# A change to a kernel

A Trainium2 kernel in raw Bass. Each change is traced through the code before it is run; then its result is given, and at the end why.

## The inputs

The reference program's inputs, by name, type and shape:

~~~text
x: float32 [12500, 64]
src: int32 [412500]
dst: int32 [412500]
edge_attr_4: float32 [412500, 4]
L0_gnn_weight: float32 [64, 64]
L1_gnn_Wm1: float32 [132, 64]
L1_gnn_bm1: float32 [64]
L1_gnn_gm1: float32 [64]
L1_gnn_betm1: float32 [64]
L1_gnn_Wm2: float32 [64, 64]
L1_gnn_bm2: float32 [64]
L1_gnn_gm2: float32 [64]
L1_gnn_betm2: float32 [64]
L1_gnn_Wu1: float32 [128, 64]
L1_gnn_bu1: float32 [64]
L1_gnn_gu1: float32 [64]
L1_gnn_betu1: float32 [64]
L1_gnn_Wu2: float32 [64, 64]
L1_gnn_bu2: float32 [64]
L1_gnn_gu2: float32 [64]
L1_gnn_betu2: float32 [64]
~~~

## The kernel

This version passes the check below. Parts that the changes do not touch are left out, as marked.

~~~python
from contextlib import ExitStack
import numpy as np
import concourse.bass as bass
from concourse import mybir
F32 = mybir.dt.float32
BF16 = mybir.dt.bfloat16
I32 = mybir.dt.int32
U16 = mybir.dt.uint16
ALU = mybir.AluOpType
ACT = mybir.ActivationFunctionType
AX = mybir.AxisListType.X
ds = bass.ds
P = 128
N, D, E = 12500, 64, 412500
NCH = -(-N // P)
NC = NCH + 1
NFAKE = NCH * P
NROW = NC * P
# ... lines 19 to 24 left out
REC = 8
TB = 16
NPAIRS = (E + NCH * (2 * P - 1 + 7)) // (2 * P) + 1
NBLK = -(-2 * NPAIRS // TB)
NBLK += NBLK % 2
NT = NBLK * TB
# ... lines 31 to 33 left out
ROW = 68
INVLAM, SQ, LAM, REAL = D, D + 1, D + 2, D + 3
NIT = 7
CPI = NCH // NIT
AGW = D + 1
EPS = 1e-5
BIG = 28900
# ... lines 41 to 43 left out
def build(nc, x, src, dst, attr, w0t, wm1, bm1, gm1, betm1, wm2, bm2, gm2, betm2,
          wu1, bu1, gu1, betu1, wu2, bu2, gu2, betu2, out):
    ctx = ExitStack()
    dram = lambda name, shape, dt: nc.dram_tensor(name, shape, dt, kind="Internal").ap()
    rec_d = dram("rec_d", ((NBLK + 2) * P * TB, REC), F32)
    ids_d = dram("ids_d", (TCOL * P,), I32)
    h0_d = dram("h0_d", (NROW, ROW), F32)
    rows_d = dram("rows_d", (NBLK + 2, P, TB * ROW), F32)
    slots_d = dram("slots_d", (NBLK, TB * P), BF16)
    b_d = dram("b_d", (NROW, D), F32)
# ... lines 54 to 57 left out
    with ctx:
# ... lines 59 to 61 left out
        def sem(name):
            s = nc.alloc_semaphore(name)
            phase_sems.append(s)
            return s
        def end_phase():
            nc.all_engine_barrier()
            nc.clear_and_free_semaphores(phase_sems)
            nc.all_engine_barrier()
            phase_sems.clear()
        X = sb("X", [P, NCH, D])
        HA = sb("HA", [P, NC * (D + AGW)])
        HB = HA[:, 0:NC * D]
        AG = HA[:, NC * D:NC * (D + AGW)]
# ... lines 75 to 78 left out
        ident = sb("ident", [P, P])
# ... lines 80 to 85 left out
        big = sb("big", [P, BIG])
        H3 = HB[:, 0:NCH * D].rearrange("p (c d) -> p c d", d=D)
        s_i, d_i = big[:, 0:COLS].bitcast(I32), big[:, COLS:2 * COLS].bitcast(I32)
        top = [0]
        def take(words, dt=F32):
            a = big[:, top[0]:top[0] + words]
            top[0] += words
            assert top[0] <= BIG, top[0]
            return a if dt == F32 else a.bitcast(dt)
        ps = ctx.enter_context(nc.psum_tensor("ps", [P, 4096], F32))
        passed = {e: nc.alloc_semaphore(f"passed_{e}") for e in ("v", "a", "p", "t", "s")}
        def hold(eng, who, s, value):
            eng.wait_ge(s, value)
            eng.sem_inc(passed[who], 1)
        def chain(eng, s, loop=False):
            k = [0]
            def link(ins):
                k[0] += 1
                ins.then_inc(s, 1)
                eng.wait_ge(s, k[0])
            def done():
                eng.wait_ge(s, k[0])
                eng.sem_inc(s, -k[0])
            return (link, done) if loop else (link, k)
# ... lines 110 to 120 left out
        with nc.Block() as block:
# ... lines 122 to 141 left out
            def _(v):
                v.memset(X[:, :, :], 0.0).then_inc(s_c, 1)
                v.memset(s_i[:, LASTE:COLS], NFAKE).then_inc(s_c, 1)
                v.memset(d_i[:, LASTE:COLS], N).then_inc(s_c, 1)
                v.wait_ge(s_p, 10)
                v.tensor_copy(iota_f[:, :], iota_i[:, :]).then_inc(s_c, 1)
                v.tensor_copy(iota_b[:, :], iota_i[:, :]).then_inc(s_c, 1)
                v.tensor_copy(ident_b[:, :], ident[:, :]).then_inc(s_c, 1)
                v.wait_ge(s_ip, 1)
                v.tensor_copy(iota_p[:, :], iota_pi[:, :]).then_inc(s_c, 1)
            @block.sync
            def _(sp):
                sp.wait_ge(s_c, 1)
                full = (NCH - 1) * P
                sp.dma_start(X[:, 0:NCH - 1, :], x[0:full, :].rearrange("(c p) d -> p c d", p=P)).then_inc(s_ld, 16)
                sp.dma_start(X[0:N - full, NCH - 1, :], x[full:N, :]).then_inc(s_ld, 16)
                sp.wait_ge(s_ld, 32)
# ... lines 159 to 188 left out
        end_phase()
        top[0] = 0
        top[0] = 2 * COLS
# ... lines 192 to 204 stand in the diff
        ta, tt, tv = [0], [0], [0]
        with nc.Block() as block:
            @block.sync
            def _(sp):
# ... lines 209 to 211 left out
                sp.wait_ge(s_w, 1)
                for h in range(2):
                    sp.dma_start(wblk[h * D:(h + 1) * D, h * D:(h + 1) * D], w0t).then_inc(s_st, 16)
                sp.wait_ge(s_v, 82)
                sp.dma_start(h0_d.rearrange("(c p) w -> p c w", p=P), ROWS).then_inc(s_st, 16)
# ... lines 217 to 219 left out
            def _(v):
                link, k = chain(v, s_v)
                v.memset(wblk, 0.0).then_inc(s_w, 1)
                link(v.memset(ROWS, 0.0))
                layernorm(v, link, XN, VA, TMP)
                v.wait_ge(s_a, 1)
                layernorm_end(v, link, VA, RT, T1)
                assert k[0] == 14
# ... lines 228 to 237 stand in the diff
                link(v.tensor_scalar(T2, T2, 1e-30, None, ALU.max))
                v.wait_ge(s_a, 3)
                refine(v, link, XN, T1, RC)
# ... lines 241 to 243 left out
                artanh_finish(v, link, RT, LP, LM, SE, T1, T2, AT)
                assert k[0] == 44, k
# ... lines 246 to 264 left out
                link(v.tensor_tensor(T1, T1, AT, ALU.mult))
                link(v.reciprocal(T2, T1))
                link(v.tensor_scalar(RC, padrow[:, :], -1.0, 1.0, ALU.mult, ALU.add))
                link(v.tensor_tensor(ROWS[:, 0:NCH, LAM], T1, RC, ALU.mult))
                link(v.tensor_tensor(ROWS[:, 0:NCH, INVLAM], T2, RC, ALU.mult))
                link(v.tensor_copy(ROWS[:, 0:NCH, REAL], RC))
                assert k[0] == 82, k
            @block.scalar
# ... lines 273 to 281 stand in the diff
                a.wait_ge(s_v, 29)
                a.activation(LP, RT, ACT.Ln, bias=1.0).then_inc(s_a, 1)
                a.activation(LM, RT, ACT.Ln, bias=1.0, scale=-1.0).then_inc(s_a, 1)
                a.wait_ge(s_v, 47)
                a.activation(T1, RC, ACT.Tanh).then_inc(s_a, 1)
                a.wait_ge(s_v, 55)
                a.activation(HN, T1, ACT.Sqrt).then_inc(s_a, 1)
                a.wait_ge(s_v, 60)
                a.activation(LP, RT, ACT.Ln, bias=1.0).then_inc(s_a, 1)
                a.activation(LM, RT, ACT.Ln, bias=1.0, scale=-1.0).then_inc(s_a, 1)
# ... lines 292 to 307 stand in the diff
        PC = HA[:, COLS + COLS // 2:3 * COLS].bitcast(BF16).rearrange("p (j c) -> p j c", c=3)
        J = 26
        NS = COLS // J
        L = 8
        NW = 4
        GJ = J // 2
        CH = 15
# ... lines 315 to 338 left out
        earlier = take(GJ * GJ // 2 + 1, BF16)[:, 0:GJ * GJ]
# ... lines 340 to 342 left out
        stage = [take(NW * L * REC) for _ in range(2)]
# ... lines 344 to 365 left out
        NHI, NLO = 13, 8
        assert NHI * NLO >= NC and COLS % NLO == 0
        PW = 496
# ... lines 369 to 371 left out
        LO = [big[:, late_at + COLS // 2 + b * (NLO * PW // 2):late_at + COLS // 2 + (b + 1) * (NLO * PW // 2)].bitcast(BF16)
              for b in range(2)]
        assert late_at + COLS // 2 + NLO * PW <= late_end
        HI = [HA[:, 3 * COLS // 2 + b * (NHI * PW // 2):3 * COLS // 2 + (b + 1) * (NHI * PW // 2)].bitcast(BF16) for b in range(2)]
# ... lines 376 to 390 left out
        Y = [ps[:, 1024 + b * 512:1024 + b * 512 + NW * CH * L] for b in range(2)]
# ... lines 392 to 395 left out
        s_v, s_cntd, s_mm, s_pool, s_ld, s_bl, s_clr, s_blank, h_rdy, h_used, s_hist, s_cast = (
            sem(f"so_{k}") for k in ("v", "cntd", "mm", "pool", "ld", "bl", "clr", "blank", "hrdy", "hused", "hist", "cast"))
# ... lines 398 to 407 left out
        with nc.Block() as block:
# ... lines 409 to 682 left out
            def _(a):
# ... lines 684 to 692 left out
                def segments(b):
                    consume(a, seg_rdy)
                    consume(a, da_free[b])
                    for n in range(ACTD):
                        j = J - ACTD + n
                        a.activation(DH[b][:, j * WS:(j + 1) * WS], iota_w, ACT.Square, scale=-1.0,
                                     bias=seg_f[b][:, j:j + 1]).then_inc(s_sq, 1)
                    for n in range(ACTD):
# ... lines 701 to 703 left out
                        last = a.activation(o, o, ACT.Relu, scale=-1.0, bias=1.0)
# ... lines 705 to 753 left out
        def piece3(v, link, src, tmp, table):
            link(v.tensor_copy(table[:, :, 0, :], src))
            link(v.tensor_tensor(tmp, src, table[:, :, 0, :], ALU.subtract))
            link(v.tensor_copy(table[:, :, 1, :], tmp))
            link(v.tensor_tensor(tmp, tmp, table[:, :, 1, :], ALU.subtract))
            link(v.tensor_copy(table[:, :, 2, :], tmp))
        OTP = ps[:, 0:1024].bitcast(BF16)
# ... lines 761 to 778 left out
        def load_records(sp, q, extra=()):
# ... lines 780 to 805 left out
        def onehots(v, q, b, i):
            hold(v, "v", q.rec_in[b], i * 16 + 16)
            hold(v, "v", q.ot_used[b], i + 1)
            for t in range(TB):
                last = v.tensor_scalar(q.O[b][:, t * P:(t + 1) * P], iota_b[:, :], q.rec[b][:, t * REC:t * REC + 1],
                                       None, ALU.is_equal)
            last.then_inc(q.oh[b], 1)
# ... lines 813 to 821 left out
        def copy_onehots(a, q, k):
            hold(a, "a", q.ot_done, k + 1)
            hold(a, "a", q.xs_done, k + 1)
            for n in range(2):
                last = a.activation(q.OT[:, n * 1024:(n + 1) * 1024], OTP[:, n * 1024:(n + 1) * 1024], ACT.Copy)
            last.then_inc(q.ot_cp, 1)
# ... lines 828 to 841 left out
        end_phase()
        top[0] = 0
        TW = 3 * D + 4
        T0 = take(NC * TW // 2, BF16)
        T0w = T0.rearrange("p (c w) -> p c w", w=TW)
# ... lines 847 to 869 stand in the diff
        XY, X2A = HA[:, 0:NT], HA[:, NT:2 * NT]
        R2 = HA[:, 0:NT]
        QT = TB // 4
        G = [take(TB * ROW) for _ in range(4)]
        G3 = [g.rearrange("p (t w) -> p t w", w=ROW) for g in G]
# ... lines 875 to 878 left out
        SB = [HA[:, 2 * NT + (b + 1) * 1024:2 * NT + (b + 2) * 1024].bitcast(BF16) for b in range(2)]
        OT = [take(TB * P // 2, BF16) for _ in range(2)]
# ... lines 881 to 890 left out
        s_oh, ot_rdy, s_e, slot_st = (sem(f"l0_{k}") for k in ("oh", "ot", "e", "slotst"))
        PARTS = (0, 16, 32, 44, NBLK // 4)
# ... lines 893 to 898 stand in the diff
            k1 = PARTS[q + 1] * 4 if q < 3 else NBLK
            c = slice(PARTS[q] * 4 * TB, k1 * TB)
            return c, c.stop - c.start
        def each_block(eng, body, part=None):
            for q in range(4):
                with eng.Fori(PARTS[q], PARTS[q + 1]) as i:
# ... lines 905 to 931 left out
        with nc.Block() as block:
            @block.sync
# ... lines 934 to 939 stand in the diff
                    b = g % 2
                    consume(sp, slot_rdy[g])
# ... lines 942 to 945 left out
                    sp.dma_start(SB[b], slots_d[ds(k, 1), :].to_broadcast([P, TB * P])).then_inc(sb_in[b], 16)
# ... lines 947 to 971 left out
            def _(a):
                def indices(g):
                    consume(a, rec_in[g], 16)
                    a.activation(idx[g % 2], rec3[g][:, :, 1], ACT.Copy).then_inc(idx_rdy[g % 2], 1)
                    a.activation(slot[g], rec3[g][:, :, 0], ACT.Copy).then_inc(slot_rdy[g], 1)
# ... lines 977 to 984 left out
                def part_functions(q):
# ... lines 986 to 989 left out
                    a.activation(W1[:, 0:n], R2[:, c], ACT.Ln, bias=1.0).then_inc(s_logs, 1)
                    a.activation(W2[:, 0:n], R2[:, c], ACT.Ln, bias=1.0, scale=-1.0).then_inc(s_logs, 1)
# ... lines 992 to 995 left out
            def _(t):
                for h in range(2):
                    t.sem_inc(xs_free[h], 1)
                def step(g, i, k, last=False, end=False):
                    consume(t, ot_rdy)
                    chunks = chunks_of(t, k * (TB // 2))
                    for q in range(4):
                        consume(t, xs_free[q % 2])
                        for n in range(QT):
                            o = q * QT + n
# ... lines 1006 to 1014 stand in the diff
                    consume(v, s_oh)
                    v.sem_inc(ot_rdy, 1)
                    v.sem_inc(sb_free[b], 1)
                def step(g, i, k, last=False, end=False):
                    if not last:
# ... lines 1020 to 1029 left out
                    v.tensor_copy(EDG3[:, ds(k * TB, TB), :], G3[g][:, :, SQ:SQ + 3]).then_inc(s_e, 1)
# ... lines 1031 to 1036 left out
                def part_weights(q):
                    c, n = part_columns(q)
                    w1, w2, w3, w4, r = W1[:, 0:n], W2[:, 0:n], W3[:, 0:n], W4[:, 0:n], R2[:, c]
                    link, done = chain(v, s_n, loop=True)
# ... lines 1041 to 1056 left out
        top[0] = 0
        W1, W2 = take(NT), take(NT)
        top[0] = mark0
        LAMA = EDG3[:, :, 1]
        ssq, pn, lp, lm, se, t1, t2, at_ = [take(1) for _ in range(8)]
        s_v, s_a, s_t = sem("w_v"), sem("w_a"), sem("w_t")
# ... lines 1063 to 1084 left out
            def _(a):
                a.activation(W2, R2, ACT.Square, accum_out=ssq).then_inc(s_a, 1)
                a.wait_ge(s_v, 1)
                a.activation(pn, ssq, ACT.Sqrt).then_inc(s_a, 1)
                a.wait_ge(s_v, 7)
                a.activation(lp, ssq, ACT.Ln, bias=1.0).then_inc(s_a, 1)
                a.activation(lm, ssq, ACT.Ln, bias=1.0, scale=-1.0).then_inc(s_a, 1)
                a.wait_ge(s_v, 27)
                a.activation(R2, R2, ACT.Exp, scale=-1.0).then_inc(s_a, 1)
            @block.tensor
            def _(t):
                t.wait_ge(s_a, 1)
                t.matmul(ps[:, 0:1], ones[:, :], ssq, start=True, stop=True).then_inc(s_t, 1)
# ... lines 1098 to 1106 left out
        def add_sums(v, q, b, i, k, width, stride, base):
            chunks = chunks_of(v, k * (TB // 2))
            for n in range(TB // 2):
# ... lines 1110 to 1114 left out
                c0 = base + n // (TB // 4) * 512 + n % (TB // 4) * stride
# ... lines 1116 to 1120 left out
        top[0] = 0
# ... lines 1122 to 1141 left out
        def weighted_onehots(eng, who, g, i, tiles):
            hold(eng, who, in4[g], i * 32 + 32)
            hold(eng, who, w_in[g], i * 2 + 1)
            for n in tiles:
                last = eng.tensor_scalar(O4[g][:, n * P:(n + 1) * P], iota_f[:, :],
                                         rec4[g][:, n * REC:n * REC + 1], wl[g][:, n:n + 1], ALU.is_equal, ALU.mult)
            last.then_inc(oh4[g], 1)
        with nc.Block() as block:
            @block.gpsimd
            def _(gp):
                each_block(gp, lambda g, i: weighted_onehots(gp, "p", g, i, range(POOL0)))
            @block.scalar
            def _(a):
                def weights(g, i):
# ... lines 1156 to 1160 left out
                    for n in range(POOL0, ACT0):
                        a.activation(apart[n - POOL0], iota_f[:, :], ACT.Square, scale=-1.0,
                                     bias=rec4[g][:, n * REC:n * REC + 1]).then_inc(s_apart, 1)
                    for n in range(POOL0, ACT0):
                        a.wait_ge(s_apart, n - POOL0 + 1)
                        last = a.activation(O4[g][:, n * P:(n + 1) * P], apart[n - POOL0], ACT.Relu,
                                            scale=wneg[g][:, n:n + 1], bias=wl[g][:, n:n + 1])
# ... lines 1168 to 1202 left out
            def _(t):
                for b in range(2):
                    t.sem_inc(u0.freed[b], 1)
                    t.sem_inc(u0.mm[b], u0.mm_start)
                def products(g, i):
# ... lines 1208 to 1210 left out
                    for n in range(TB):
# ... lines 1212 to 1214 left out
                        if n % (TB // 2) == TB // 2 - 1:
                            m.then_inc(u0.mm[b], 1)
# ... lines 1217 to 1219 left out
        top[0] = NC * AGW
        U = take(NCH * D).rearrange("p (c d) -> p c d", d=D)
        V = take(NCH * D).rearrange("p (c d) -> p c d", d=D)
        un, sc, t1, mean, var, rt = [take(NCH) for _ in range(6)]
        s_v, s_a = sem("m_v"), sem("m_a")
        with nc.Block() as block:
            @block.vector
            def _(v):
                link, k = chain(v, s_v)
                link(v.tensor_tensor(AG, AG, u0.AG2, ALU.add))
                A3 = AG[:, 0:NCH * AGW].rearrange("p (c d) -> p c d", d=AGW)
# ... lines 1231 to 1240 stand in the diff
                v.wait_ge(s_a, 2)
                refine(v, link, rt, un, t1)
                link(v.tensor_copy(un, rt))
                v.wait_ge(s_a, 3)
                link(v.tensor_scalar(sc, sc, MAXNORM, None, ALU.min))
                link(v.reciprocal(t1, un))
                link(v.tensor_tensor(sc, sc, t1, ALU.mult))
# ... lines 1248 to 1278 stand in the diff
            @block.sync
            def _(sp):
                sp.wait_ge(s_w, 3)
                for h in range(2):
                    for part in range(2):
# ... lines 1284 to 1328 stand in the diff
        G = [take(TB * D) for _ in range(4)]
        rec = [take(TB * REC) for _ in range(4)]
        rec3 = [r.rearrange("p (t w) -> p t w", w=REC) for r in rec]
        idx = [take(TB, I32) for _ in range(2)]
        SB = [take(TB * P // 2, BF16) for _ in range(2)]
        OT = [take(TB * P // 2, BF16) for _ in range(2)]
# ... lines 1335 to 1354 left out
        s_w, s_wd, rec_seen, rt_rdy, rcp_rdy, at_rdy, at_free, s_oh, ot_rdy, s_e, sum_rdy, e_rdy, e_cp, e_free, bn_rdy, s_bn = (
            sem(f"l1_{k}") for k in ("w", "wd", "recseen", "rt", "rcp", "at", "atfree", "oh", "ot", "e", "sum",
# ... lines 1357 to 1365 left out
        with nc.Block() as block:
# ... lines 1367 to 1400 left out
            def _(a):
# ... lines 1402 to 1409 left out
                def keep(b, k):
                    consume(a, e_rdy)
                    consume(a, bn_free[b])
                    consume(a, e_st[b], 16)
                    a.activation(E1[b], E1P, ACT.Copy).then_inc(e_cp, 1)
                    consume(a, e_cp)
                    a.sem_inc(bn_rdy, 1)
                    a.sem_inc(e_free, 1)
                    a.dma_start(e1_d[ds(k, 1), :, :].rearrange("k p w -> p (k w)"), E1[b]).then_inc(e_st[b], 16)
# ... lines 1419 to 1437 left out
            def _(t):
# ... lines 1439 to 1442 left out
                def turn(g):
                    consume(t, rec_seen)
                    consume(t, at_free)
                    t.transpose(RECT, rec[g], ident[:, :]).then_inc(rt_rdy, 1)
# ... lines 1447 to 1527 left out
        def batchnorm_edges(name, gamma, beta, scale, shift, bias=None, pad_of=None):
# ... lines 1529 to 1534 left out
                def _(sp):
                    n = 0
                    for t_, a_ in ((g, gamma), (be, beta)) + (((bi, bias),) if bias is not None else ()):
                        for h in range(2):
                            sp.dma_start(t_[h * D:(h + 1) * D, :], a_.rearrange("(n a) -> n a", a=1)).then_inc(s_d, 16)
                    sp.wait_ge(s_d, 96 if bias is not None else 64)
                @block.tensor
                def _(t):
                    t.wait_ge(s_v, 5)
                    t.matmul(ps[:, 0:2], fold[:, :], sums, start=True, stop=True).then_inc(s_t, 1)
                    if pad_of is not None:
                        t.matmul(ps[:, 512:513], w2blk[:, :], pad_of[:, :], start=True, stop=True).then_inc(s_t, 1)
                @block.scalar
                def _(a):
                    a.wait_ge(s_v, 15)
                    a.activation(t3, t2, ACT.Sqrt).then_inc(s_a, 1)
                    if pad_of is None:
                        a.wait_ge(s_v, 25)
                        a.activation(zpad[:, :], shift, ACT.Relu).then_inc(s_a, 1)
# ... lines 1554 to 1593 left out
        top[0] = mark1
        Z = [take(TB * D) for _ in range(2)]
        s_w, s_wd, s_bn = sem("y_w"), sem("y_wd"), sem("y_bn")
# ... lines 1597 to 1618 left out
            def _(a):
                for b in range(2):
                    a.sem_inc(y_mm[b], 1)
                def relu(g, i):
                    b = g % 2
                    hold(a, "a", y_in[g], i * 16 + 16)
                    hold(a, "a", y_mm[b], i * 2 + (1 + g // 2))
                    a.activation(Z[b], E1[g], ACT.Relu, bias=shift1[:, :], scale=scale1[:, :]).then_inc(y_z[b], 1)
                each_block(a, relu)
            @block.tensor
            def _(t):
                t.wait_ge(s_wd, 32)
                with t.Fori(0, NBLK // 2) as i:
                    for b in range(2):
                        hold(t, "t", y_z[b], i + 1)
                        hold(t, "t", y_free[b], i + 1)
                        for h in range(2):
                            m = t.matmul(ps[:, b * 1024 + h * 512:b * 1024 + (h + 1) * 512], w2blk[:, :],
                                         Z[b][:, h * 512:(h + 1) * 512], start=True, stop=True)
                        m.then_inc(y_mm[b], 1)
# ... lines 1639 to 1654 left out
        top[0] = 0
        u1 = Sums("u1", D)
# ... lines 1657 to 1662 left out
        s_v, s_t = sem("v_v"), sem("v_t")
# ... lines 1664 to 1667 left out
            def _(t):
                t.wait_ge(s_v, 2)
                t.matmul(ps[:, 0:P], ones[:, :], t2m, start=True, stop=True)
                t.matmul(ps[:, 512:512 + P], ones[:, :], w2s, start=True, stop=True).then_inc(s_t, 1)
            @block.vector
            def _(v):
                link, k = chain(v, s_v)
                link(v.tensor_scalar(t2m, ident[:, :], scale2[:, :], None, ALU.mult))
                link(v.tensor_scalar(w2s, ident[:, :], shift2[:, :], None, ALU.mult))
                v.wait_ge(s_t, 1)
                link(v.tensor_tensor(w2s, w2blk[:, :], ps[:, 0:P], ALU.mult))
                link(v.tensor_copy(s_f, ps[:, 512:512 + P]))
                link(v.memset(AG, 0.0))
                link(v.memset(u1.AG2, 0.0))
        AGS = [2048, 3072]
        POOL1 = 7
        def plain_onehots(eng, b, tiles):
            for n in tiles:
                last = eng.tensor_scalar(u1.O[b][:, n * P:(n + 1) * P], iota_f[:, :],
                                         u1.rec[b][:, n * REC:n * REC + 1], None, ALU.is_equal)
            last.then_inc(u1.oh[b], 1)
        with nc.Block() as block:
# ... lines 1690 to 1737 left out
            def _(t):
                for b in range(2):
                    t.sem_inc(u1.freed[b], 1)
                def product(b, i, first=False):
                    hold(t, "t", v_z[b], i + 1)
                    if not first:
                        hold(t, "t", v_s[b], i)
                    for p in range(8):
                        o = p * P
                        m = t.matmul(YP[b][:, o:o + P], Z[b][:, o:o + P], w2s, start=True, stop=True)
                    m.then_inc(v_y[b], 1)
# ... lines 1749 to 1772 left out
            def _(v):
# ... lines 1774 to 1778 left out
                def shifted(b, i):
# ... lines 1780 to 1782 left out
                    v.tensor_tensor(MSG[b].rearrange("p (n w) -> p n w", w=P), YP[b].rearrange("p (n w) -> p n w", w=P),
                                    s_f.unsqueeze(1).to_broadcast([P, TB // 2, P]), ALU.add).then_inc(v_s[b], 1)
# ... lines 1785 to 1789 left out
                with v.Fori(1, NBLK // 2) as i:
                    shifted(0, i)
                    plain(0, i)
                    add_sums(v, u1, 1, i - 1, i * 2 - 1, D, D, AGS[1])
                    shifted(1, i)
                    plain(1, i)
                    add_sums(v, u1, 0, i, i * 2, D, D, AGS[0])
                add_sums(v, u1, 1, NBLK // 2 - 1, NBLK - 1, D, D, AGS[1])
        end_phase()
# ... lines 1799 to 1820 stand in the diff
            refine(v, link, t3, t1, t4)
            link(v.reciprocal(t1, t3))
            link(v.tensor_tensor(sc, gamma, t1, ALU.mult))
            link(v.tensor_tensor(t1, mv[:, 0:1], sc, ALU.mult))
            link(v.tensor_tensor(sh, beta, t1, ALU.subtract))
        with nc.Block() as block:
            @block.sync
            def _(sp):
                sp.wait_ge(s_w, 3)
                sp.dma_start(wu1p[:, 0:D], wu1).then_inc(s_wd, 16)
                sp.dma_start(wu2p[0:D, 0:D], wu2).then_inc(s_wd, 16)
                for n, a_ in enumerate((bu1, bu2, gu1, gu2, betu1, betu2)):
                    sp.dma_start(colp[0:D, n:n + 1], a_.rearrange("(n a) -> n a", a=1)).then_inc(s_wd, 16)
                sp.wait_ge(s_wd, 128)
            @block.vector
# ... lines 1836 to 1873 stand in the diff
        s_v, s_a = sem("f2_v"), sem("f2_a")
# ... lines 1875 to 1929 stand in the diff
        'L1_gnn_gu2', 'L1_gnn_betu2']
def kernel(**inputs):
# ... lines 1932 to 1948 left out
~~~

## The check

Each version is built for the chip and then run in the instruction-level simulator with its race detector on. The run must end, and the outputs must be finite and agree with the reference within bounds. A version can fail by a data race, a semaphore race, a deadlock, NaN or inf, wrong values, a read of memory that it has not written, or a refusal by the build. The simulator fills memory that was never written with NaN and refuses most reads of bytes that still belong to an earlier tile. The race detector takes semaphore waits and drains, with what follows from them, as order. Queue order serves between TensorE's matmuls and transposes, except in the row-tile case below; on another engine it does not order a compute instruction's write after an earlier compute instruction's read, whatever the distance. It also counts as data races, when nothing orders them, two engines on one PSUM bank and 32-partition quadrant, reads included; two matmuls from different row tiles of one tiling mode into one bank and quadrant; and two Pool instructions in which different Q7 cores both read or both write the same 16 partitions, the cores being counted from each operand's start partition. A wait on an engine's compute instruction covers its earlier compute instructions. Most reads of SBUF or PSUM bytes last written under another tensor's name are refused, padding included.

## Change 1, to the kernel above

~~~diff
--- before.py
+++ after.py
@@ -192,13 +192,14 @@
         TMP = AG[:, 0:NCH * D].rearrange("p (c d) -> p c d", d=D)
         MX = take(NCH * D)
         ROWS = take(NC * ROW).rearrange("p (c w) -> p c w", w=ROW)
-        stage = take(CPI * D)
-        hT = take(CPI * D)
+        W = CPI * D
+        hT = [take(W) for _ in range(2)]
+        TRO, MMO = (0, 1024), (2048, 3072)
         wblk = take(P)
         sv = [take(NC) for _ in range(12)]
         s_v, s_a, s_t, s_w, s_st = (sem(f"n0_{k}") for k in "vatws")
         s_edges = sem("n0_edges")
-        g_in, g_tr, g_cp, g_mm, g_out = (sem(f"n0g_{k}") for k in ("in", "tr", "cp", "mm", "out"))
+        g_tr, g_cp, g_mm, g_out = (sem(f"n0g_{k}") for k in ("tr", "cp", "mm", "out"))
         NPAIR = CPI // 2
         M3 = MX.rearrange("p (c d) -> p c d", d=D)
         XN, MN, VA, RT, LP, LM, SE, T1, T2, AT, RC, HN = [a[:, 0:NCH] for a in sv]
@@ -228,10 +229,9 @@
                 link(v.tensor_tensor(TMP, H3, H3, ALU.mult))
                 link(v.tensor_reduce(T1, TMP, AX, ALU.add))
                 link(v.tensor_scalar(T1, T1, 1e-30, None, ALU.max))
-                with v.Fori(0, NIT) as i:
-                    v.tensor_copy(stage, HB[:, ds(i * (CPI * D), CPI * D)]).then_inc(g_in, 1)
-                    hold(v, "v", g_mm, i + 1)
-                    v.tensor_copy(MX[:, ds(i * (CPI * D), CPI * D)], ps[:, 1024:1024 + CPI * D]).then_inc(g_out, 1)
+                for i in range(NIT):
+                    v.wait_ge(g_mm, i + 1)
+                    v.tensor_copy(MX[:, i * W:(i + 1) * W], ps[:, MMO[i % 2]:MMO[i % 2] + W]).then_inc(g_out, 1)
                 v.wait_ge(g_out, NIT)
                 link(v.tensor_tensor(TMP, M3, M3, ALU.mult))
                 link(v.tensor_reduce(T2, TMP, AX, ALU.add))
@@ -273,9 +273,11 @@
             def _(a):
                 a.wait_ge(s_v, 7)
                 a.activation(RT, VA, ACT.Sqrt).then_inc(s_a, 1)
-                with a.Fori(0, NIT) as i:
-                    hold(a, "a", g_tr, i + 1)
-                    a.activation(hT, ps[:, 0:CPI * D], ACT.Copy).then_inc(g_cp, 1)
+                for i in range(NIT):
+                    a.wait_ge(g_tr, i + 1)
+                    if i >= 2:
+                        a.wait_ge(g_mm, i - 1)
+                    a.activation(hT[i % 2], ps[:, TRO[i % 2]:TRO[i % 2] + W], ACT.Copy).then_inc(g_cp, 1)
                 a.wait_ge(s_v, 20)
                 a.activation(XN, T1, ACT.Sqrt).then_inc(s_a, 1)
                 a.activation(MN, T2, ACT.Sqrt).then_inc(s_a, 1)
@@ -292,16 +294,27 @@
             @block.tensor
             def _(t):
                 t.wait_ge(s_st, 32)
-                with t.Fori(0, NIT) as i:
-                    hold(t, "t", g_in, i + 1)
+                t.wait_ge(s_v, 14)
+                def turn(i):
+                    if i >= 2:
+                        t.wait_ge(g_cp, i - 1)
                     for q in range(NPAIR):
-                        m = t.transpose(ps[:, q * P:(q + 1) * P], stage[:, q * P:(q + 1) * P], ident[:, :])
+                        o = TRO[i % 2] + q * P
+                        m = t.transpose(ps[:, o:o + P], HB[:, i * W + q * P:i * W + (q + 1) * P], ident[:, :])
                     m.then_inc(g_tr, 1)
-                    hold(t, "t", g_cp, i + 1)
+                def product(i):
+                    t.wait_ge(g_cp, i + 1)
+                    if i >= 2:
+                        t.wait_ge(g_out, i - 1)
                     for q in range(NPAIR):
-                        m = t.matmul(ps[:, 1024 + q * P:1024 + (q + 1) * P], hT[:, q * P:(q + 1) * P], wblk,
-                                     start=True, stop=True)
+                        o = MMO[i % 2] + q * P
+                        m = t.matmul(ps[:, o:o + P], hT[i % 2][:, q * P:(q + 1) * P], wblk, start=True, stop=True)
                     m.then_inc(g_mm, 1)
+                turn(0)
+                for i in range(NIT):
+                    if i + 1 < NIT:
+                        turn(i + 1)
+                    product(i)
         end_phase()
         top[0] = 0
         S = HA[:, COLS:COLS + COLS // 2].bitcast(BF16)
@@ -847,23 +860,10 @@
         T0p = T0w[:, :, 0:3 * (D + 1)].rearrange("p c (q w) -> p c q w", q=3)
         T0q, T2q = T0p[:, :, :, 0:D], T0p[:, :, :, D:D + 1]
         mark0 = top[0]
-        R0 = take(NC * ROW).rearrange("p (c w) -> p c w", w=ROW)
-        R0t = AG[:, 0:NC * D].rearrange("p (c d) -> p c d", d=D)
-        q2t = take(NC).unsqueeze(2)
-        s_v, s_in = sem("t0_v"), sem("t0_in")
-        with nc.Block() as block:
-            @block.sync
-            def _(sp):
-                sp.dma_start(R0, h0_d.rearrange("(c p) w -> p c w", p=P)).then_inc(s_in, 16)
-                sp.wait_ge(s_in, 16)
-            @block.vector
-            def _(v):
-                link, k = chain(v, s_v)
-                v.wait_ge(s_in, 16)
-                piece3(v, link, R0[:, :, 0:D], R0t, T0q)
-                piece3(v, link, R0[:, :, SQ:SQ + 1], q2t, T2q)
-        end_phase()
-        top[0] = mark0
+        R0 = big[:, mark0:mark0 + NC * ROW].rearrange("p (c w) -> p c w", w=ROW)
+        R0t = HA[:, 0:NC * D].rearrange("p (c d) -> p c d", d=D)
+        assert NC * ROW <= NT * 3 and NC * D <= 2 * NT
+        s_split, s_table, t0_rdy = sem("t0_v"), sem("t0_in"), sem("t0_rdy")
         EDG = take(NT * 3)
         EDG3 = EDG.rearrange("p (n w) -> p n w", w=3)
         mark0 = top[0]
@@ -893,6 +893,7 @@
         WPART = 16 * 4 * TB
         W1, W2 = [HA[:, 2 * NT + 3 * 1024 + n * WPART:2 * NT + 3 * 1024 + (n + 1) * WPART] for n in range(2)]
         W3, W4 = take(WPART), HA[:, 2 * NT:2 * NT + WPART]
+        q2t = W3[:, 0:NC].unsqueeze(2)
         assert WPART <= TB * D and 2 * NT + 3 * 1024 + 2 * WPART <= NC * (D + AGW)
         s_n, s_dist, s_root, s_clip, s_logs = (sem(f"l0_{k}") for k in ("norm", "dist", "root", "clip", "logs"))
         def part_columns(q):
@@ -934,6 +935,7 @@
             def _(sp):
                 for g in range(4):
                     sp.dma_start(rec3[g], rec_tile[g]).then_inc(rec_in[g], 16)
+                sp.dma_start(R0, h0_d.rearrange("(c p) w -> p c w", p=P)).then_inc(s_table, 16)
                 for b in range(2):
                     sp.sem_inc(sb_free[b], 1)
                 def spread(g, i, k, last=False, end=False):
@@ -1006,9 +1008,15 @@
                             m = t.matmul(XS[q % 2][:, n, 0:3 * D + 3], OT3[g % 2][:, o, :],
                                          T0[:, ds(chunks[o // 2] * TW, 3 * D + 3)], start=True, stop=True)
                         m.then_inc(xs_rdy[q % 2], 1)
+                t.wait_ge(t0_rdy, 1)
                 each_block(t, step)
             @block.vector
             def _(v):
+                split, _count = chain(v, s_split)
+                v.wait_ge(s_table, 16)
+                piece3(v, split, R0[:, :, 0:D], R0t, T0q)
+                piece3(v, split, R0[:, :, SQ:SQ + 1], q2t, T2q)
+                v.sem_inc(t0_rdy, 1)
                 def onehot(b):
                     consume(v, sb_in[b], 16)
                     v.tensor_scalar(OT[b], SB[b], iota_p[:, 0:1], None, ALU.is_equal).then_inc(s_oh, 1)
@@ -1231,10 +1239,9 @@
                 link(v.tensor_tensor(t1, A3[:, :, D], padrow[:, :], ALU.add))
                 link(v.reciprocal(t1, t1))
                 link(v.tensor_tensor(U, A3[:, :, 0:D], bcast(t1, D), ALU.mult))
-                link(v.tensor_scalar(V, U, 0.0, None, ALU.min))
                 v.wait_ge(s_a, 1)
+                link(v.tensor_scalar(V, V, 1.0, -1.0, ALU.min, ALU.add))
                 link(v.scalar_tensor_tensor(out=U, in0=U, scalar=0.0, in1=V, op0=ALU.max, op1=ALU.add))
-                link(v.tensor_scalar(U, U, -1.0, None, ALU.add))
                 link(v.tensor_tensor(V, U, U, ALU.mult))
                 link(v.tensor_reduce(un, V, AX, ALU.add))
                 link(v.tensor_scalar(un, un, 1e-30, None, ALU.max))
@@ -1248,31 +1255,31 @@
                 link(v.tensor_tensor(U, U, bcast(sc, D), ALU.mult))
                 link(v.tensor_tensor(X[:, :, :], X[:, :, :], U, ALU.add))
                 layernorm(v, link, mean, var, V)
-                assert k[0] == 26
+                assert k[0] == 25
                 v.wait_ge(s_a, 4)
                 layernorm_end(v, link, var, rt, t1)
             @block.scalar
             def _(a):
-                a.wait_ge(s_v, 5)
-                a.activation(V, V, ACT.Exp).then_inc(s_a, 1)
-                a.wait_ge(s_v, 10)
+                a.wait_ge(s_v, 4)
+                a.activation(V, U, ACT.Exp).then_inc(s_a, 1)
+                a.wait_ge(s_v, 9)
                 a.activation(rt, un, ACT.Sqrt).then_inc(s_a, 1)
-                a.wait_ge(s_v, 15)
+                a.wait_ge(s_v, 14)
                 a.activation(sc, un, ACT.Tanh).then_inc(s_a, 1)
-                a.wait_ge(s_v, 26)
+                a.wait_ge(s_v, 25)
                 a.activation(rt, var, ACT.Sqrt).then_inc(s_a, 1)
         end_phase()
         top[0] = 0
         T1 = take(NC * 3 * D // 2 + 8, BF16)[:, 0:NC * 3 * D]
         mark1 = top[0]
-        stage = take(CPI * D)
-        hT = take(CPI * D)
+        hT = [take(CPI * D) for _ in range(2)]
+        TRO = (0, 3072)
         wab = take(4 * D)
         bm1b = take(D)
         SA, SB = take(CPI * D), take(CPI * D)
         SA3, SB3 = (z.rearrange("p (c d) -> p c d", d=D) for z in (SA, SB))
-        s_w, s_wd, s_bd, g_in, g_tr, g_cp, g_mm, g_sp, g_end = (sem(f"n1_{k}") for k in
-                                                        ("w", "wd", "bd", "in", "tr", "cp", "mm", "sp", "end"))
+        s_w, s_wd, s_bd, g_a, g_b, g_tr, g_cp, g_mm, g_sp = (sem(f"n1_{k}") for k in
+                                                        ("w", "wd", "bd", "a", "b", "tr", "cp", "mm", "sp"))
         PAB = ps[:, 1024:1024 + CPI * 2 * D].rearrange("p (c w) -> p c w", w=2 * D)
         W = CPI * D
         with nc.Block() as block:
@@ -1284,45 +1291,63 @@
                         sp.dma_start(wab[h * D:(h + 1) * D, (2 * h + part) * D:(2 * h + part + 1) * D],
                                      wm1[part * D:(part + 1) * D, :]).then_inc(s_wd, 16)
                 sp.dma_start(bm1b, bm1.rearrange("(a n) -> a n", a=1).to_broadcast([P, D])).then_inc(s_wd, 16)
-                sp.wait_ge(g_end, 1)
-                sp.dma_start(b_d.rearrange("(c p) d -> p c d", p=P),
-                             AG[:, 0:NC * D].rearrange("p (c d) -> p c d", d=D)).then_inc(s_bd, 16)
-                sp.wait_ge(s_bd, 16)
+                b_rows = b_d.rearrange("(c p) d -> p c d", p=P)
+                sp.dma_start(b_rows[:, NCH:NC, :], AG[:, NCH * D:NC * D].unsqueeze(1)).then_inc(s_bd, 16)
+                for i in range(NIT):
+                    sp.wait_ge(g_b, i + 1)
+                    sp.dma_start(b_rows[:, i * CPI:(i + 1) * CPI, :],
+                                 AG[:, i * W:(i + 1) * W].rearrange("p (c d) -> p c d", d=D)).then_inc(s_bd, 16)
+                sp.wait_ge(s_bd, 16 * (NIT + 1))
             @block.vector
             def _(v):
                 v.memset(wab, 0.0).then_inc(s_w, 1)
                 v.memset(AG[:, NCH * D:NC * D], 0.0).then_inc(s_w, 1)
                 v.memset(T1[:, NCH * 3 * D:NC * 3 * D], 0.0).then_inc(s_w, 1)
                 v.wait_ge(s_wd, 80)
-                with v.Fori(0, NIT) as i:
-                    v.tensor_copy(stage, HB[:, ds(i * W, W)]).then_inc(g_in, 1)
-                    hold(v, "v", g_mm, i + 1)
-                    link, done = chain(v, g_sp, loop=True)
-                    link(v.tensor_copy(SB3, PAB[:, :, D:2 * D]))
-                    link(v.tensor_copy(AG[:, ds(i * W, W)], SB))
+                link, k = chain(v, g_sp)
+                for i in range(NIT):
+                    v.wait_ge(g_mm, i + 1)
                     link(v.tensor_tensor(SA3, PAB[:, :, 0:D], bm1b.unsqueeze(1).to_broadcast([P, CPI, D]), ALU.add))
-                    piece3(v, link, SA3, SB3, T1[:, ds(i * (CPI * 3 * D), CPI * 3 * D)].rearrange(
-                        "p (c q d) -> p c q d", q=3, d=D))
-                    done()
-                v.sem_inc(g_end, 1)
+                    v.sem_inc(g_a, 1)
+                    piece3(v, link, SA3, SB3, T1[:, i * 3 * W:(i + 1) * 3 * W].rearrange("p (c q d) -> p c q d", q=3, d=D))
             @block.scalar
             def _(a):
-                with a.Fori(0, NIT) as i:
-                    hold(a, "a", g_tr, i + 1)
-                    a.activation(hT, ps[:, 0:W], ACT.Copy).then_inc(g_cp, 1)
+                def keep(i):
+                    a.wait_ge(g_tr, i + 1)
+                    if i >= 2:
+                        a.wait_ge(g_mm, i - 1)
+                    a.activation(hT[i % 2], ps[:, TRO[i % 2]:TRO[i % 2] + W], ACT.Copy).then_inc(g_cp, 1)
+                keep(0)
+                for i in range(NIT):
+                    if i + 1 < NIT:
+                        keep(i + 1)
+                    a.wait_ge(g_mm, i + 1)
+                    a.activation(AG[:, i * W:(i + 1) * W].rearrange("p (c d) -> p c d", d=D), PAB[:, :, D:2 * D], ACT.Copy
+                                 ).then_inc(g_b, 1)
             @block.tensor
             def _(t):
                 t.wait_ge(s_wd, 80)
-                with t.Fori(0, NIT) as i:
-                    hold(t, "t", g_in, i + 1)
+                def turn(i):
+                    if i >= 2:
+                        t.wait_ge(g_cp, i - 1)
                     for q in range(NPAIR):
-                        m = t.transpose(ps[:, q * P:(q + 1) * P], stage[:, q * P:(q + 1) * P], ident[:, :])
+                        o = TRO[i % 2] + q * P
+                        m = t.transpose(ps[:, o:o + P], HB[:, i * W + q * P:i * W + (q + 1) * P], ident[:, :])
                     m.then_inc(g_tr, 1)
-                    hold(t, "t", g_cp, i + 1)
+                def product(i):
+                    t.wait_ge(g_cp, i + 1)
+                    if i >= 1:
+                        t.wait_ge(g_a, i)
+                        t.wait_ge(g_b, i)
                     for q in range(NPAIR):
-                        m = t.matmul(ps[:, 1024 + q * 2 * P:1024 + (q + 1) * 2 * P], hT[:, q * P:(q + 1) * P], wab,
+                        m = t.matmul(ps[:, 1024 + q * 2 * P:1024 + (q + 1) * 2 * P], hT[i % 2][:, q * P:(q + 1) * P], wab,
                                      start=True, stop=True)
                     m.then_inc(g_mm, 1)
+                turn(0)
+                for i in range(NIT):
+                    if i + 1 < NIT:
+                        turn(i + 1)
+                    product(i)
         end_phase()
         top[0] = mark1
         QT = TB // 4
@@ -1799,22 +1824,26 @@
         top[0] = NC * D
         Y1 = take(NCH * P)
         Y2 = HA[:, 0:NCH * P]
-        stage = take(CPI * P)
-        stage3 = stage.rearrange("p (c w) -> p c w", w=P)
-        uT = take(CPI * P)
+        stage = [take(CPI * P) for _ in range(2)]
+        stage3 = [z.rearrange("p (c w) -> p c w", w=P) for z in stage]
+        uT = [take(CPI * P) for _ in range(2)]
         wu1p, wu2p = take(P), take(P)
         colp = take(6)
         mv1, mv2 = take(2), take(2)
         nst = take(25 * 6)
+        NS5 = N // 25
         t1, sc1, sh1, sc2, sh2, t3, t4 = [take(1) for _ in range(7)]
         s_w, s_wd, s_cp, s_bn, s_v, s_a, s_o, s_out = (sem(f"f_{k}") for k in ("w", "wd", "cp", "bn", "v", "a", "o", "out"))
         f_in, f_tr, f_u, f_mm, f_y = (sem(f"f1_{k}") for k in ("in", "tr", "u", "mm", "y"))
         W = CPI * P
         WD = CPI * D
-        def node_stats(v, link, Y, mv, gamma, beta, sc, sh, s_act, count):
-            for n in range(25):
-                last = v.bn_stats(nst[:, n * 6:(n + 1) * 6], Y[:, n * (N // 25):(n + 1) * (N // 25)])
-            link(last)
+        def chunk_stats(v, link, Y, i):
+            done = lambda n: min(n * W // NS5, 25)
+            for n in range(done(i), done(i + 1)):
+                ins = v.bn_stats(nst[:, n * 6:(n + 1) * 6], Y[:, n * NS5:(n + 1) * NS5])
+                if n == 24:
+                    link(ins)
+        def node_stats(v, link, mv, gamma, beta, sc, sh, s_act, count):
             link(v.bn_aggr(mv, nst))
             link(v.tensor_scalar(t1, mv[:, 1:2], EPS, None, ALU.add))
             v.wait_ge(s_act, count)
@@ -1836,38 +1865,59 @@
             def _(v):
                 for z in (wu1p, wu2p, colp):
                     v.memset(z, 0.0).then_inc(s_w, 1)
-                v.tensor_tensor(AG[:, 0:NC * D], AG[:, 0:NC * D], u1.AG2, ALU.add).then_inc(s_w, 1)
-                v.wait_ge(s_w, 4)
-                with v.Fori(0, NIT) as i:
-                    v.tensor_copy(stage3[:, :, 0:D], HB[:, ds(i * WD, WD)].rearrange("p (c d) -> p c d", d=D)
-                                  ).then_inc(f_in, 1)
-                    v.tensor_copy(stage3[:, :, D:P], AG[:, ds(i * WD, WD)].rearrange("p (c d) -> p c d", d=D)
-                                  ).then_inc(f_in, 1)
-                    hold(v, "v", f_tr, i + 1)
-                v.wait_ge(f_y, NIT)
+                def concat(i):
+                    if i >= 2:
+                        v.wait_ge(f_tr, i - 1)
+                    c = slice(i * WD, (i + 1) * WD)
+                    v.tensor_copy(stage3[i % 2][:, :, 0:D], HB[:, c].rearrange("p (c d) -> p c d", d=D)).then_inc(f_in, 1)
+                    v.tensor_tensor(stage3[i % 2][:, :, D:P], AG[:, c].rearrange("p (c d) -> p c d", d=D),
+                                    u1.AG2[:, c].rearrange("p (c d) -> p c d", d=D), ALU.add).then_inc(f_in, 1)
+                concat(0)
+                concat(1)
                 link, k = chain(v, s_v)
-                node_stats(v, link, Y1, mv1, colp[:, 2:3], colp[:, 4:5], sc1, sh1, s_a, 1)
+                for i in range(NIT):
+                    if i + 2 < NIT:
+                        concat(i + 2)
+                    v.wait_ge(f_y, i + 1)
+                    chunk_stats(v, link, Y1, i)
+                node_stats(v, link, mv1, colp[:, 2:3], colp[:, 4:5], sc1, sh1, s_a, 1)
             @block.tensor
             def _(t):
                 t.wait_ge(s_wd, 128)
-                with t.Fori(0, NIT) as i:
-                    hold(t, "t", f_in, i * 2 + 2)
+                def turn(i):
+                    t.wait_ge(f_in, i * 2 + 2)
+                    if i:
+                        t.wait_ge(f_u, i)
                     for c in range(CPI):
-                        m = t.transpose(ps[:, c * P:(c + 1) * P], stage[:, c * P:(c + 1) * P], ident[:, :])
+                        m = t.transpose(ps[:, c * P:(c + 1) * P], stage[i % 2][:, c * P:(c + 1) * P], ident[:, :])
                     m.then_inc(f_tr, 1)
-                    hold(t, "t", f_u, i + 1)
+                def product(i):
+                    t.wait_ge(f_u, i + 1)
+                    if i:
+                        t.wait_ge(f_y, i)
                     for o in range(0, W, 512):
                         n = min(512, W - o)
-                        m = t.matmul(ps[:, 2048 + o:2048 + o + n], wu1p, uT[:, o:o + n], start=True, stop=True)
+                        m = t.matmul(ps[:, 2048 + o:2048 + o + n], wu1p, uT[i % 2][:, o:o + n], start=True, stop=True)
                     m.then_inc(f_mm, 1)
+                turn(0)
+                for i in range(NIT):
+                    if i + 1 < NIT:
+                        turn(i + 1)
+                    product(i)
             @block.scalar
             def _(a):
                 a.wait_ge(s_wd, 128)
-                with a.Fori(0, NIT) as i:
-                    hold(a, "a", f_tr, i + 1)
-                    a.activation(uT, ps[:, 0:W], ACT.Copy).then_inc(f_u, 1)
-                    hold(a, "a", f_mm, i + 1)
-                    a.activation(Y1[:, ds(i * W, W)], ps[:, 2048:2048 + W], ACT.Identity, bias=colp[:, 0:1]).then_inc(f_y, 1)
+                def keep(i):
+                    a.wait_ge(f_tr, i + 1)
+                    if i >= 2:
+                        a.wait_ge(f_mm, i - 1)
+                    a.activation(uT[i % 2], ps[:, 0:W], ACT.Copy).then_inc(f_u, 1)
+                keep(0)
+                for i in range(NIT):
+                    if i + 1 < NIT:
+                        keep(i + 1)
+                    a.wait_ge(f_mm, i + 1)
+                    a.activation(Y1[:, i * W:(i + 1) * W], ps[:, 2048:2048 + W], ACT.Identity, bias=colp[:, 0:1]).then_inc(f_y, 1)
                 a.wait_ge(s_v, 3)
                 a.activation(t3, t1, ACT.Sqrt).then_inc(s_a, 1)
         f_z, f_mm, f_y = (sem(f"f2_{k}") for k in ("z", "mm", "y"))
@@ -1875,55 +1925,72 @@
         with nc.Block() as block:
             @block.scalar
             def _(a):
-                with a.Fori(0, NIT) as i:
-                    a.activation(stage, Y1[:, ds(i * W, W)], ACT.Relu, bias=sh1, scale=sc1).then_inc(f_z, 1)
-                    hold(a, "a", f_mm, i + 1)
-                    a.activation(Y2[:, ds(i * W, W)], ps[:, 0:W], ACT.Identity, bias=colp[:, 1:2]).then_inc(f_y, 1)
+                def relu(i):
+                    if i >= 2:
+                        a.wait_ge(f_mm, i - 1)
+                    a.activation(stage[i % 2], Y1[:, i * W:(i + 1) * W], ACT.Relu, bias=sh1, scale=sc1).then_inc(f_z, 1)
+                relu(0)
+                for i in range(NIT):
+                    if i + 1 < NIT:
+                        relu(i + 1)
+                    a.wait_ge(f_mm, i + 1)
+                    a.activation(Y2[:, i * W:(i + 1) * W], ps[:, i % 2 * 2048:i % 2 * 2048 + W], ACT.Identity, bias=colp[:, 1:2]
+                                 ).then_inc(f_y, 1)
                 a.wait_ge(s_v, 3)
                 a.activation(t3, t1, ACT.Sqrt).then_inc(s_a, 1)
             @block.tensor
             def _(t):
-                with t.Fori(0, NIT) as i:
-                    hold(t, "t", f_z, i + 1)
+                for i in range(NIT):
+                    t.wait_ge(f_z, i + 1)
+                    if i >= 2:
+                        t.wait_ge(f_y, i - 1)
                     for o in range(0, W, 512):
                         n = min(512, W - o)
-                        m = t.matmul(ps[:, o:o + n], wu2p, stage[:, o:o + n], start=True, stop=True)
+                        c = i % 2 * 2048 + o
+                        m = t.matmul(ps[:, c:c + n], wu2p, stage[i % 2][:, o:o + n], start=True, stop=True)
                     m.then_inc(f_mm, 1)
-                    hold(t, "t", f_y, i + 1)
             @block.vector
             def _(v):
-                v.wait_ge(f_y, NIT)
                 link, k = chain(v, s_v)
-                node_stats(v, link, Y2, mv2, colp[:, 3:4], colp[:, 5:6], sc2, sh2, s_a, 1)
+                for i in range(NIT):
+                    v.wait_ge(f_y, i + 1)
+                    chunk_stats(v, link, Y2, i)
+                node_stats(v, link, mv2, colp[:, 3:4], colp[:, 5:6], sc2, sh2, s_a, 1)
         f_z, f_tr, f_add = (sem(f"f3_{k}") for k in ("z", "tr", "add"))
         with nc.Block() as block:
             @block.scalar
             def _(a):
-                with a.Fori(0, NIT) as i:
-                    a.activation(stage, Y2[:, ds(i * W, W)], ACT.Relu, bias=sh2, scale=sc2).then_inc(f_z, 1)
-                    hold(a, "a", f_add, i + 1)
+                for i in range(NIT):
+                    if i >= 2:
+                        a.wait_ge(f_tr, i - 1)
+                    a.activation(stage[i % 2], Y2[:, i * W:(i + 1) * W], ACT.Relu, bias=sh2, scale=sc2).then_inc(f_z, 1)
             @block.tensor
             def _(t):
-                with t.Fori(0, NIT) as i:
-                    hold(t, "t", f_z, i + 1)
+                for i in range(NIT):
+                    t.wait_ge(f_z, i + 1)
+                    if i >= 2:
+                        t.wait_ge(f_add, i - 1)
                     for c in range(CPI):
-                        m = t.transpose(ps[:, c * P:(c + 1) * P], stage[:, c * P:(c + 1) * P], ident[:, :])
+                        o = i % 2 * 2048 + c * P
+                        m = t.transpose(ps[:, o:o + P], stage[i % 2][:, c * P:(c + 1) * P], ident[:, :])
                     m.then_inc(f_tr, 1)
             @block.vector
             def _(v):
-                XF = X[:, :, :].rearrange("p c d -> p (c d)")
-                with v.Fori(0, NIT) as i:
-                    hold(v, "v", f_tr, i + 1)
-                    o = XF[:, ds(i * WD, WD)].rearrange("p (c d) -> p c d", d=D)
-                    v.tensor_tensor(o, o, ps[:, 0:W].rearrange("p (c w) -> p c w", w=P)[:, :, 0:D], ALU.add
+                for i in range(NIT):
+                    v.wait_ge(f_tr, i + 1)
+                    o = X[:, i * CPI:(i + 1) * CPI, :]
+                    h = i % 2 * 2048
+                    v.tensor_tensor(o, o, ps[:, h:h + W].rearrange("p (c w) -> p c w", w=P)[:, :, 0:D], ALU.add
                                     ).then_inc(f_add, 1)
             @block.sync
             def _(sp):
-                sp.wait_ge(f_add, NIT)
                 full = (NCH - 1) * P
-                sp.dma_start(out[0:full, :].rearrange("(c p) d -> p c d", p=P), X[:, 0:NCH - 1, :]).then_inc(s_out, 16)
+                for i in range(NIT):
+                    sp.wait_ge(f_add, i + 1)
+                    c0, c1 = i * CPI, min((i + 1) * CPI, NCH - 1)
+                    sp.dma_start(out[c0 * P:c1 * P, :].rearrange("(c p) d -> p c d", p=P), X[:, c0:c1, :]).then_inc(s_out, 16)
                 sp.dma_start(out[full:N, :], X[0:N - full, NCH - 1, :]).then_inc(s_out, 16)
-                sp.wait_ge(s_out, 32)
+                sp.wait_ge(s_out, 16 * (NIT + 1))
 _INS = ['x', 'src', 'dst', 'edge_attr_4', 'L0_gnn_weight',
         'L1_gnn_Wm1', 'L1_gnn_bm1', 'L1_gnn_gm1', 'L1_gnn_betm1', 'L1_gnn_Wm2', 'L1_gnn_bm2', 'L1_gnn_gm2',
         'L1_gnn_betm2', 'L1_gnn_Wu1', 'L1_gnn_bu1', 'L1_gnn_gu1', 'L1_gnn_betu1', 'L1_gnn_Wu2', 'L1_gnn_bu2',
~~~

### Trace

1. Hunks, in the diff's order.
 - n0: `stage` goes and `hT` becomes a pair. Transposes land at `TRO` = 0/1024, products at `MMO` = 2048/3072. `g_in` goes and the loops are unrolled.
 - l0: the separate split block and its `end_phase` go. `R0` lies over `EDG`, `R0t` over `HA[0:NC*D]`, `q2t` over `W3`. New semaphores `s_split`, `s_table`, `t0_rdy`.
 - m: the minimum moves to after Exp, and one link is dropped.
 - n1: `hT` pair, `TRO` = 0/3072, one `PAB`, `g_a`/`g_b`, ScalarE writes `AG`, seven chunked stores to `b_d`.
 - f1, f2, f3: `stage` and `uT` pairs, two PSUM halves in f2/f3, chunked statistics, chunked output DMAs.

2. Sizes. NCH = 98, NC = 99, CPI = 14, NIT = 7, NPAIR = 7, CPI*D = 896. NPAIRS = 438176 // 256 + 1 = 1712, NBLK = 214, NT = 3424.

3. n0 buffers. `TRO` covers banks 0-1 and 2-3, `MMO` banks 4-5 and 6-7. Can `turn(i)` overwrite a bank still being copied? `turn(2)` waits `g_cp` >= 1, which is copy 0, the last user of banks 0-1; `turn(6)` waits 5, copy 4. `product(2)` waits `g_out` >= 1, the evacuation of product 0. ScalarE copy 2 waits `g_mm` >= 1 before rewriting `hT[0]`. These close it.

4. n0 source. Is `HB` final when TensorE reads it? `t.wait_ge(s_v, 14)` matches `assert k[0] == 14`, and the next vector line already reads `H3`. Nothing printed writes `HB` later in the block. Three links after 14 make 17, then three more after the loop make 20, as `a.wait_ge(s_v, 20)` wants. Progress: `turn(0)`, `turn(1)`, copy 0, `product(0)`; no cycle.

5. l0 overlays. `R0` takes 99*68 = 6732 words, under `EDG`'s 10272. `R0t` takes 6336, under 2*NT = 6848, so it misses `W4` and `SB`, which start at 6848. `q2t` needs 99 of 1024 words. `R0` is loaded on `s_table` and the vector queue waits 16 before reading it. Each `piece3` link waits for its own instruction, so `T0` is complete at `v.sem_inc(t0_rdy, 1)`, and TensorE waits for that before `each_block`. The `EDG3` copy follows on the same engine, after those waits. The writers of `XY` and `X2A` are left out, so nothing is claimed of them. The split waits only on a DMA, so it adds no cycle.

6. m arithmetic. max(U,0) + min(exp(U),1) - 1 equals the old max(U,0) + exp(min(U,0)) - 1. Could Exp overflow? Only above about 88, which an average of tangent features should not reach. Counts: U is link 4, V 5, U 6, square 7, reduce 8, clamp 9, so the waits 4, 9, 14 and 25 each drop by one correctly. `V` is written by ScalarE before the vector reads it under `s_a` >= 1.

7. n1, transposes and `hT`. `TRO` covers banks 0-1 and 6-7. `PAB` is 1024 to 2816, banks 2 to 5. `turn(i)` waits `g_cp` >= i-1 and `keep(i)` waits `g_mm` >= i-1, as in step 3. `product(i)` waits `g_a` >= i and `g_b` >= i, so neither reader of the previous product meets the next write.

8. n1, the two readers of `PAB` against each other. VectorE, trip 0: `v.wait_ge(g_mm, i + 1)`, then `link(v.tensor_tensor(SA3, PAB[:, :, 0:D], ...))`. ScalarE, trip 0: `keep(1)`, `a.wait_ge(g_mm, i + 1)`, then `a.activation(AG[...], PAB[:, :, D:2 * D], ACT.Copy)`. Both need `g_mm` >= 1. Does anything order one read behind the other?

9. The vector queue waits on `s_wd`, `g_mm` and its own `g_sp`; it never waits on `g_b`. The scalar queue waits on `g_tr` and `g_mm`; it never waits on `g_a`. Only TensorE (both) and sync (`g_b`) consume those two. `keep(1)` orders the scalar read only behind TensorE work: `turn(1)` is issued before `product(0)` and does not depend on the vector read. So the two reads of trip 0 are unordered.

10. Do they share a bank? In chunk c the a-half is columns 1024+128c to +63 and the b-half +64 to +127. Chunks 0 to 3 fill bank 2, and so on to bank 5. Both operands span all 128 partitions and all four banks. Disjoint columns do not help: the Trainium skill's PSUM page says ScalarE and VectorE on one bank and quadrant collide, reads against reads included, with error 1004 and wrong data. The check counts that pair as a data race. The removed code had VectorE read both halves, and ScalarE read only banks 0-1.

11. Trip 3: both wait `g_mm` >= 4. Trip 6: both wait 7. Each trip has the same unordered pair.

12. n1, rest. `s_wd` reaches 5*16 = 80. The pad row store follows `s_w` >= 3; the chunk stores follow `g_b`; the last wait is 16*8 = 128. `SA3`/`SB3` are chained on one engine. No other fault.

13. f1. `turn(i)` waits `f_u` >= i and `product(i)` waits `f_y` >= i, with banks 0-3 and 4-7 used once per trip. `concat(i+2)` waits `f_tr` >= i+1 before rewriting its stage. Trip 0: turn 0, keep 0, turn 1, keep 1, product 0, output 0; no cycle. The groups finished after chunk i are i*1792 // 500, with 7 giving 25; group 24 ends at 12500, inside 12544, and every group is covered by its `f_y`. `big` use is 6336 + 12544 + 7168 + 256 + 6 + 4 + 150 + 7 = 26471, under 28900.

14. f2 and f3. The halves 0 and 2048 are reused after `f_y` or `f_add` >= i-1, and stages after `f_mm` or `f_tr` >= i-1. In each block only one other engine reads PSUM. Output chunks end at min(98, 97) = 97, then the tail: eight DMAs, 128. These close.

15. Weighing. The one fault found is the ScalarE and VectorE pair on `PAB` in n1, banks 2 to 5, released by the same `g_mm` value with no wait between them. It stands on every trip and nothing traced earlier fails. The forecast is a PSUM bank conflict, reported as a data race.

Verdict before the run: it fails with a data race (chance of passing: 4 in 100).

### Result

The version failed with a data race.

~~~text
PsumBankConflict: PSUM bank conflict (core 0): Activation READ(ps) and the earlier DVE READ(ps) both use PSUM bank 2, partitions 0-31, and nothing orders them: the earlier instruction is DVE instruction #11217 and engine Activation is only synchronized with DVE instructions through #11216.
Prior Instruction I-9474 : DVE TensorTensor wait:S[n1_mm]>=1 out=[dt.float32@big_set+11624:[[28900, 128], [1, 896]]] in=[dt.float32@ps_set+1024:[[4096, 128], [128, 14], [1, 64]], dt.float32@big_set+11560:[[28900, 128], [0, 14], [1, 64]]] op=AluOpType.add  update:S[n1_sp]++1
Current Instruction I-9578 : ACT Activation wait:S[n1_mm]>=1 out=[dt.float32@HA_set+6336:[[12771, 128], [1, 896]]] in=[dt.float32@ps_set+1088:[[4096, 128], [128, 14], [1, 64]], 0, 1, 0] func=ActivationFunctionType.Copy  update:S[n1_b]++1
~~~

## Trying a fix

Steps 8 to 11 found this fault. DVE's `SA3` add reads `ps` from 1024 and Activation's `AG` copy reads from 1088, both in bank 2, both on `n1_mm` >= 1. The copy must wait for `g_a` >= `i + 1`, incremented after DVE's only `PAB` read.

~~~diff
--- before.py
+++ after.py
@@ -1323,4 +1323,5 @@
                         keep(i + 1)
                     a.wait_ge(g_mm, i + 1)
+                    a.wait_ge(g_a, i + 1)
                     a.activation(AG[:, i * W:(i + 1) * W].rearrange("p (c d) -> p c d", d=D), PAB[:, :, D:2 * D], ACT.Copy
                                  ).then_inc(g_b, 1)
~~~

The link wait completes the DVE read before `g_a` rises, so the copy follows it on every trip; `product(i + 1)` already waits for both. The vector queue never waits on `g_b` itself, and `product(i)`, which its add of trip i waits for, needs only `g_b` >= `i`, the copy of the trip before, so no cycle forms. The next `g_a` increment comes after `product(i + 1)`, hence after the new wait. The remaining risk is a hidden fault in f1 to f3, where the recounted waits close, or in left-out lines. Chance of passing: 90 in 100.

The patched version passed the check.

The run confirms that ordering the copy behind `g_a` removes the reported conflict and that nothing later fails the check; the patched version was not run on a chip. This cures the fault and gives up the overlap of the two `PAB` reads. "The copy must wait for `g_a`" is too strong: the `SA3` add could wait for `g_b` instead. The printed f1 to f3 show no second place to mend.

## Why change 1 failed

The deciding rule is in the check and in the Trainium skill's PSUM page: two engines on one bank and quadrant collide, read against read and at disjoint columns included. Before the change the two reads of `PAB` were both VectorE instructions, so no second engine met them. On a chip the harm comes when the reads overlap: the page measured that pair raising `PSUM_COLLISION` (status 1004), with readers mostly getting wrong data.

The trace in hindsight. The forecast was right, for the right cause. Steps 8 to 10 decided it. One false detail, step 5: "so it misses `W4` and `SB`, which start at 6848". `W4` starts at 2*NT = 6848, but `SB[0]` starts at 2*NT + 1024 = 7872. `R0t` ends at 6336, so it misses both. Step 5 left `XY` and `X2A` to unprinted writers, and the patched version passes with that layout. Step 6 assumed that `U` stays well below 88. The pass shows outputs within bounds on these inputs, not that limit on `U` in general.

To carry over. When the evacuation of a PSUM tile is split between ScalarE and VectorE, check that one read waits for the other's completion wherever they share a bank and quadrant; both waiting on the matmul does not order them, and disjoint columns do not separate them.
